# A change to a kernel

A Trainium2 kernel in raw Bass. Each change is traced through the code before it is run; then its result is given, and at the end why.

## The inputs

From the reference program:

~~~python
kernel_name = 'mk_seq_preln_d1_jaxref_r8_2ebc8a'
_drawn_inputs = setup_inputs
def setup_inputs(seed: int=0):
    np.random.seed(seed)
    _w = jnp.asarray
    def _L0_attn_setup():
        import jax, jax.numpy as jnp
        import numpy as np
        HIDDEN = 256
        N_HEADS = 16
        HEAD_DIM = HIDDEN // N_HEADS
        def rotate_half(x):
            x1, x2 = jnp.split(x, 2, axis=-1)
            return jnp.concatenate([-x2, x1], axis=-1)
        key = jax.random.key(seed)
        k0, k1, k2, k3, k4 = jax.random.split(key, 5)
        B, S = (1, 256)
        scale = 1.0 / np.sqrt(HIDDEN)
        return {'hidden_states': jax.random.normal(k0, (B, S, HIDDEN), dtype=jnp.float32), 'Wq': jax.random.normal(k1, (HIDDEN, HIDDEN), dtype=jnp.float32) * scale, 'Wk': jax.random.normal(k2, (HIDDEN, HIDDEN), dtype=jnp.float32) * scale, 'Wv': jax.random.normal(k3, (HIDDEN, HIDDEN), dtype=jnp.float32) * scale, 'Wo': jax.random.normal(k4, (HIDDEN, HIDDEN), dtype=jnp.float32) * scale, 'gate': jnp.zeros((1, N_HEADS, 1, 1), dtype=jnp.float32)}
    _L0_attn_in = _L0_attn_setup()
    def _L0_ffn_setup():
        import jax, jax.numpy as jnp
        import numpy as np
        B, S, D, H = (4, 256, 256, 1024)
        def fwht(x):
            orig_shape = x.shape
            n = orig_shape[-1]
            x = x.reshape(-1, n)
            h = 1
            while h < n:
                xb = x.reshape(-1, n // (2 * h), 2, h)
                a = xb[:, :, 0, :]
                b = xb[:, :, 1, :]
                x = jnp.stack([a + b, a - b], axis=2).reshape(-1, n)
                h *= 2
            scale = jnp.asarray(1.0 / np.sqrt(n), dtype=x.dtype)
            return (x * scale).reshape(orig_shape)
        key = jax.random.key(seed)
        kx, k1, k2, k3 = jax.random.split(key, 4)
        x = jax.random.normal(kx, (B, S, D), dtype=jnp.float32)
        W1 = jax.random.normal(k1, (H, D), dtype=jnp.float32) * (1.0 / np.sqrt(D))
        W2 = jax.random.normal(k2, (D, H), dtype=jnp.float32) * (1.0 / np.sqrt(H))
        W3 = jax.random.normal(k3, (H, D), dtype=jnp.float32) * (1.0 / np.sqrt(D))
        return {'x': x, 'W1': W1, 'W2': W2, 'W3': W3}
    _L0_ffn_in = _L0_ffn_setup()
    _d = {'L0_attn_hidden_states': _L0_attn_in['hidden_states'], 'L0_attn_Wq': _L0_attn_in['Wq'], 'L0_attn_Wk': _L0_attn_in['Wk'], 'L0_attn_Wv': _L0_attn_in['Wv'], 'L0_attn_Wo': _L0_attn_in['Wo'], 'L0_attn_gate': _L0_attn_in['gate'], 'L0_ffn_W1': _L0_ffn_in['W1'], 'L0_ffn_W2': _L0_ffn_in['W2'], 'L0_ffn_W3': _L0_ffn_in['W3']}
    _x0 = _d['L0_attn_hidden_states']
    _d['L0_attn_hidden_states'] = jax.random.normal(jax.random.fold_in(jax.random.key(seed), 1), (4, 256, 256), dtype=_x0.dtype)
    del _x0
    return _d
def setup_inputs(seed=0):
    import zlib
    import numpy as np
    out = dict(_drawn_inputs(seed))
    spreads = {'L0_attn_gate': (0.0, 2.0)}
    factors = {}
    for name, (base, spread) in spreads.items():
        noise = np.random.default_rng([zlib.crc32(name.encode()), seed]).standard_normal(out[name].shape)
        drawn = base * np.exp(spread * noise) if base else spread * noise
        out[name] = jnp.asarray(drawn.astype(out[name].dtype))
    for name, factor in factors.items():
        out[name] = (out[name] * factor).astype(out[name].dtype)
    return out
~~~

## The kernel

This version passes the check below. Parts that the changes do not touch are left out, as marked.

~~~python
from contextlib import ExitStack
import numpy as np
import concourse.bass as bass
from concourse import mybir
F32 = mybir.dt.float32
F32R = mybir.dt.float32r
ALU = mybir.AluOpType
ACT = mybir.ActivationFunctionType
AX = mybir.AxisListType
P = 128
NB, S, D = 4, 256, 256
NH, HD = 16, 16
FF = 1024
TT = S // P
DC = D // P
FC = FF // P
NG = NH // 4
HH = NH // DC
STRIP = 32
VW = HD + 1
MAXROW = 64
EPS = 1e-5
SCALE = HD ** -0.5
C_ID, C_HAD, C_COS, C_SIN, C_MASK = 0, P, 2 * P, 2 * P + S, 2 * P + 2 * S
NCONST = C_MASK + HH
# ... lines 26 to 40 left out
def build(nc, x, wqT, wkT, wvT, woT, gate, w1T, w3T, w2T, const, out):
    with ExitStack() as ctx:
        def sb(name, shape, dt=F32):
            return ctx.enter_context(nc.sbuf_tensor(name, shape, dt))
        def sem(name):
            return ctx.enter_context(nc.semaphore(name))
        def bank(name):
            return ctx.enter_context(nc.psum_tensor(name, [P, 2, 256], F32))
        score_bank = [bank("score_bank0"), bank("score_bank1")]
        exp_bank = [bank("exp_bank0"), bank("exp_bank1")]
        pv_bank = bank("pv_bank")
        misc_bank = [bank("misc_bank0"), bank("misc_bank1")]
        down_bank = bank("down_bank")
        xs = sb("xs", [P, NB, TT, D])
        cst = sb("cst", [P, NCONST])
        ident = cst[:, C_ID:C_ID + P]
# ... lines 57 to 63 left out
        w2_raw = narrow_raw[:, :].rearrange("p (c n) -> p c n", c=FC)
        w2_b = wide_raw[:, 1, :, :].rearrange("p c (k n) -> p (c k) n", n=D)
# ... lines 66 to 70 left out
        w13_hi = sb("w13_hi", [P, 2, DC, FF], F32R)
        w13_lo = sb("w13_lo", [P, 2, DC, FF], F32R)
        w2_hi = sb("w2_hi", [P, FC, D], F32R)
        w2_lo = sb("w2_lo", [P, FC, D], F32R)
        wo = sb("wo", [P, NG, D])
        stats = sb("stats", [P, TT, 6])
        mv = sb("mv", [P, TT, 2])
        var_eps = sb("var_eps", [P, TT])
        rstd = sb("rstd", [P, TT])
        mhalf = sb("mhalf", [P, TT])
        xn = sb("xn", [P, TT, D])
        hT_hi = sb("hT_hi", [P, DC, S], F32R)
        hT_lo = sb("hT_lo", [P, DC, S], F32R)
        h2T_hi = sb("h2T_hi", [P, DC, S], F32R)
        h2T_lo = sb("h2T_lo", [P, DC, S], F32R)
# ... lines 86 to 108 left out
        hid_hi = sb("hid_hi", [P, 3, S], F32R)
        hid_lo = sb("hid_lo", [P, 3, S], F32R)
        parts = nc.dram_tensor("parts", [NB, 2, DC, 2, P, S], F32, kind="Internal").ap()
# ... lines 112 to 118 left out
        (ln_stats, ln_mv, ln_ve, ln_rstd, ln_xn, hT_ps, hT_hi_s, hT_lo_s, h2T_ps, h2T_hi_s, h2T_lo_s) = [
            sem(n) for n in ("ln_stats ln_mv ln_ve ln_rstd ln_xn hT_ps hT_hi_s hT_lo_s h2T_ps h2T_hi_s h2T_lo_s").split()]
# ... lines 121 to 130 left out
        (up_ps, tanh_s, gated_s, hid_s, hid_hi_s, hid_lo_s, down_ps, y_s, y_out) = [sem(n) for n in (
            "up_ps tanh_s gated_s hid_s hid_hi_s hid_lo_s down_ps y_s y_out").split()]
        block = ctx.enter_context(nc.Block())
        ROUNDS = range(-1, NB + 1)
        def chunk(b, c):
            return FC * b + c if 0 <= b < NB else None
        def chunk_bank(n):
            return (exp_bank if n % FC in (7, 0, 1, 2) else score_bank)[n % 2]
        def has(b):
            return 0 <= b < NB
        PIECES = (slice(0, 2), slice(2, 3), slice(3, 4))
        NP = len(PIECES)
        LN_ORDER = []
        LN_ORDER.append((1, 0))
        for r in ROUNDS:
            if has(r - 1):
                LN_ORDER.append((2, r - 1))
            if has(r + 2):
                LN_ORDER.append((1, r + 2))
        LN = {key: n for n, key in enumerate(LN_ORDER)}
        def xn_read(n):
            which, b = LN_ORDER[n]
            return (hT_ps if which == 1 else h2T_ps), b + 1
        @block.sync
        def _(sp):
            def xv(ap, b):
                return ap[b].rearrange("(t p) d -> p t d", p=P)
            sp.dma_start(xs[:, 0], xv(x, 0)).then_inc(x_in[0], 16)
            for m, w in enumerate((wqT, wkT)):
                sp.dma_start(wqkv_raw[:, m], w.rearrange("(c p) n -> p c n", p=P)).then_inc(wqkv_in[m], 16)
            sp.dma_start(xs[:, 1], xv(x, 1)).then_inc(x_in[1], 16)
            for m, w in enumerate((w1T, w3T)):
                sp.dma_start(wide_raw[:, m], w.rearrange("(c p) n -> p c n", p=P)).then_inc(w13_in[m], 16)
            sp.wait_ge(wqkv_hi_s, 3)
            sp.wait_ge(wqkv_lo_s, 3)
            sp.dma_start(w2_raw, w2T.rearrange("(c p) n -> p c n", p=P)).then_inc(w2_in, 16)
            for b in range(2, NB):
                sp.dma_start(xs[:, b], xv(x, b)).then_inc(x_in[b], 16)
            sp.wait_ge(wo_zero, 1)
            for j in range(4):
                sp.dma_start(wo[STRIP * j:STRIP * j + HD, :, :],
                             woT.rearrange("(g j e) n -> j e g n", j=4, e=HD)[j]).then_inc(wo_in, 16)
            def write_parts(b, c):
                for half, (t, ready) in enumerate(((part_hi, part_hi_s), (part_lo, part_lo_s))):
                    sp.wait_ge(ready, DC * b + c + 1)
                    sp.dma_start(parts[b, half, c].rearrange("m p n -> p m n"), t[:, c].bitcast(F32)).then_inc(parts_out[c], 16)
            def load_stacks(b, c):
                sp.wait_ge(parts_out[c], 32 * (b + 1))
                if b == 0:
                    sp.wait_ge(stack_zero, 2)
                else:
                    sp.wait_ge(exp_ps, NH * (b - 1) + HH * (c + 1))
                for m, stack, slots in ((0, q_stack, (0, 1, 0)), (1, k_stack, (0, 0, 1))):
                    for s, half in enumerate(slots):
                        sp.dma_start(stack[HD * s:HD * s + HD, HH * c:HH * c + HH, :].bitcast(F32),
                                     parts[b, half, c, m].rearrange("(h d) n -> d h n", d=HD)).then_inc(stack_in[c], 16)
            def load_max(b):
                sp.wait_ge(nm_lo_s, b + 1)
                sp.dma_start(q_stack[MAXROW + 1:MAXROW + 2, :, :].rearrange("o h (t n) -> o (h t) n", t=TT).bitcast(F32),
                             nmT_lo[:].bitcast(F32)).then_inc(maxrow_in, 16)
            def store(b):
                sp.wait_ge(y_s, b + 1)
                sp.dma_start(xv(out, b), xs[:, b]).then_inc(y_out, 16)
            for r in ROUNDS:
                if has(r + 1):
                    for c in range(DC):
                        write_parts(r + 1, c)
                if has(r):
                    load_max(r)
                if has(r + 1):
                    for c in range(DC):
                        load_stacks(r + 1, c)
                if has(r - 2):
                    store(r - 2)
            store(NB - 1)
            sp.wait_ge(y_out, 16 * NB)
            for c in range(DC):
                sp.wait_ge(parts_out[c], 32 * NB)
        @block.scalar
        def _(act):
# ... lines 211 to 215 left out
            for m in range(3):
                act.wait_ge(wqkv_in[m], 16)
                act.activation(wqkv_hi[:, m], wqkv_raw[:, m], ACT.Copy).then_inc(wqkv_hi_s, 1)
            def evac_hT(b):
                act.wait_ge(hT_ps, b + 1)
                if b >= 1:
                    act.wait_ge(v_ps, b)
                act.activation(hT_hi[:], misc_bank[0][:], ACT.Copy).then_inc(hT_hi_s, 1)
            def split_parts(b, c):
                act.wait_ge(rope_sum, DC * b + c + 1)
                if b >= 1:
                    act.wait_ge(parts_out[c], 32 * b)
                act.activation(part_hi[:, c], roped[:, c], ACT.Copy).then_inc(part_hi_s, 1)
            def evac_v(b):
                act.wait_ge(v_ps, b + 1)
                if b < 2:
                    act.wait_ge(v_const, 4)
                else:
                    act.wait_ge(pv_group, NG * (b - 1))
                act.activation(v_strips[b % 2][:, :, :, 0:HD],
                               misc_bank[0][:].rearrange("p t (h e) -> p t h e", e=HD), ACT.Copy).then_inc(v_sb, 1)
            def exp_elu(b):
                act.wait_ge(neg_s, b + 1)
                act.activation(elu, elu, ACT.Exp).then_inc(elu_s, 1)
            def evac_kfT(b):
                act.wait_ge(kfT_ps, b + 1)
                if b >= 1:
                    act.wait_ge(mem_ps, b)
                act.activation(kfT[:], misc_bank[0][:], ACT.Copy).then_inc(kfT_sb, 1)
            def evac_lin(b, u):
                act.wait_ge(lin_ps, 2 * b + u + 1)
                if b == 0:
                    act.wait_ge(w1_lo_s, 1)
                else:
                    act.wait_ge(comb_s, NP * b)
                act.activation(lin[:, 2 * u:2 * u + 2, :], misc_bank[u][:], ACT.Copy).then_inc(lin_sb, 1)
            def split_max(b):
                act.wait_ge(maxT_ps, b + 1)
                if b >= 1:
                    act.wait_ge(maxrow_in, 32 * b)
                act.activation(nmT_hi[:], pv_bank[0:TT * NH, 0, 0:P], ACT.Copy, scale=-1.0).then_inc(nm_hi_s, 1)
                act.wait_ge(nm_hi_s, b + 1)
                act.dma_start(q_stack[MAXROW:MAXROW + 1, :, :].rearrange("o h (t n) -> o (h t) n", t=TT).bitcast(F32),
                              nmT_hi[:].bitcast(F32)).then_inc(maxrow_in, 16)
            def exp_head(b, h):
                act.wait_ge(exp_ps, NH * b + h + 1)
                if NH * b + h >= 8:
                    act.wait_ge(pv_group, (NH * b + h - 8) // 4 + 1)
                act.activation(prob[:, h % 8], exp_bank[h % 2][:], ACT.Exp, scale=SCALE).then_inc(prob_s, 1)
            def evac_att(b, u):
                gs = PIECES[u]
                act.wait_ge(pv_group, NG * b + gs.stop)
                if b >= 1:
                    act.wait_ge(wo_ps, b)
                src = (pv_bank[:], pv_bank[:, 0:1], misc_bank[1][:, 0:1])[u]
                act.activation(att[:, gs, :], src, ACT.Copy).then_inc(att_sb, 1)
            def evac_h2T(b):
                act.wait_ge(h2T_ps, b + 1)
                if b >= 1:
                    act.wait_ge(up_ps, FC * b)
                act.activation(h2T_hi[:], pv_bank[:], ACT.Copy).then_inc(h2T_hi_s, 1)
            def ffn_tanh(n):
                act.wait_ge(up_ps, n + 1)
                if n == 0:
                    act.wait_ge(w1_lo_s, 1)
                if n >= 3:
                    act.wait_ge(hid_hi_s, n - 2)
                    act.wait_ge(hid_lo_s, n - 2)
                act.activation(ffn_work[n % 3], chunk_bank(n)[:, 0, :], ACT.Tanh, scale=0.5).then_inc(tanh_s, 1)
            def split_hid(n):
                act.wait_ge(hid_s, n + 1)
                if n >= 3:
                    act.wait_ge(down_ps, n - 2)
                act.activation(hid_hi[:, n % 3, :], ffn_work[n % 3], ACT.Copy).then_inc(hid_hi_s, 1)
            def ffn_step(n):
                if n is not None:
                    ffn_tanh(n)
                    if n % FC >= 1:
                        split_hid(n - 1)
            def split_wide(m):
                act.wait_ge(w13_in[m], 16)
                act.activation(w13_hi[:, m], wide_raw[:, m], ACT.Copy).then_inc(w13_hi_s, 1)
            def evac_hadamard(u):
                act.wait_ge(had_ps, u + 1)
                act.activation(w2_raw[:, 2 * u:2 * u + 2, :], exp_bank[u % 2][:], ACT.Copy, scale=1.0 / 64).then_inc(had_sb, 1)
            def split_w2():
                act.wait_ge(fly, 6)
                act.activation(w2_hi[:], w2_b, ACT.Copy).then_inc(w2_hi_s, 1)
            evac_hT(0)
            for m in range(2):
                split_wide(m)
            for r in ROUNDS:
                if has(r + 1):
                    split_parts(r + 1, 0)
                if has(r - 2):
                    ffn_tanh(chunk(r - 2, 7))
                if has(r + 1):
                    split_parts(r + 1, 1)
                if has(r - 2):
                    split_hid(chunk(r - 2, 7))
                if has(r - 1):
                    evac_h2T(r - 1)
# ... lines 318 to 362 left out
        def _(pool):
            pool.memset(mhalf[:], -0.5).then_inc(mhalf_set, 1)
            pool.memset(q_stack[:].bitcast(F32), 0.0).then_inc(stack_zero, 1)
            def ln_power(n):
                if n == 0:
                    pool.wait_ge(mhalf_set, 1)
                pool.wait_ge(ln_ve, n + 1)
                if n >= 1:
                    pool.wait_ge(ln_xn, TT * n)
                pool.tensor_tensor(rstd[:], var_eps[:], mhalf[:], ALU.pow).then_inc(ln_rstd, 1)
            def rope_sums(b, c):
                pool.wait_ge(feat_s, b)
                pool.wait_ge(part_hi_s, DC * b)
                pool.wait_ge(part_lo_s, DC * b)
                pool.wait_ge(rope_prod, 4 * b + 2 * c + 2)
                pool.tensor_tensor(roped[:, c], prod[:, 2 * c], prod[:, 2 * c + 1],
                                   (ALU.subtract, ALU.add)[c]).then_inc(rope_sum, 1)
            def low_parts(b):
                for c in range(DC):
                    pool.wait_ge(part_hi_s, DC * b + c + 1)
                    pool.wait_ge(parts_out[c], 32 * b)
                    pool.tensor_tensor(part_lo[:, c], roped[:, c], part_hi[:, c].bitcast(F32), ALU.subtract).then_inc(part_lo_s, 1)
            def negative_part(b):
                pool.wait_ge(rope_sum, DC * (b + 1))
                pool.tensor_scalar(elu, roped[:], 0.0, None, ALU.min).then_inc(neg_s, 1)
            def hid_low(n):
                if n is None:
                    return
                pool.wait_ge(hid_hi_s, n + 1)
                if n >= 3:
                    pool.wait_ge(down_ps, n - 2)
                pool.tensor_tensor(hid_lo[:, n % 3, :], ffn_work[n % 3], hid_hi[:, n % 3, :].bitcast(F32),
                                   ALU.subtract).then_inc(hid_lo_s, 1)
            def norm_linear(b):
                pool.wait_ge(rden_s, (NP + 1) * b + 1)
                v = lin.rearrange("p g n -> p (g n)")
                pool.tensor_tensor(v, v, rden, ALU.mult).then_inc(norm_lin, 1)
# ... lines 400 to 406 left out
            pool.wait_ge(w13_hi_s, 2)
            pool.tensor_tensor(w13_lo[:, 1], wide_raw[:, 1], w13_hi[:, 1].bitcast(F32), ALU.subtract).then_inc(w3_lo_s, 1)
            for r in range(0, NB + 1):
                if has(r + 1):
                    rope_sums(r + 1, 0)
                if has(r - 1):
                    ln_power(LN[(2, r - 1)])
                if has(r + 1):
                    rope_sums(r + 1, 1)
                hid_low(chunk(r - 2, 7))
                if has(r + 1):
                    low_parts(r + 1)
                    negative_part(r + 1)
                hid_low(chunk(r - 1, 0))
                hid_low(chunk(r - 1, 1))
                for c in range(2, FC if r == NB else FC - 1):
                    hid_low(chunk(r - 1, c))
                    if c == 3 and has(r + 2):
                        ln_power(LN[(1, r + 2)])
                    if c == 4 and has(r):
                        norm_linear(r)
                if r == 0:
                    pool.wait_ge(w2_hi_s, 1)
                    pool.tensor_tensor(w2_lo[:], w2_b, w2_hi[:].bitcast(F32), ALU.subtract).then_inc(w2_lo_s, 1)
        @block.vector
        def _(dve):
            def zeros_and_ones():
                for k in range(2):
                    dve.memset(v_strips[k][:], 0.0).then_inc(v_const, 1)
                dve.memset(mem[:], 0.0).then_inc(mem_zero, 1)
                dve.wait_ge(v_const, 2)
                for k in range(2):
                    dve.memset(v_strips[k][:, :, :, HD:VW], 1.0).then_inc(v_const, 1)
            def ln_statistics(n):
                which, b = LN_ORDER[n]
                if which == 1:
                    dve.wait_ge(x_in[b], 16)
                else:
                    dve.wait_ge(x2_s, b + 1)
                if n >= 1:
                    dve.wait_ge(ln_mv, TT * n)
                for tt in range(TT):
                    dve.bn_stats(stats[:, tt, :], xs[:, b, tt, :]).then_inc(ln_stats, 1)
                if n >= 1:
                    dve.wait_ge(ln_xn, TT * n)
                for tt in range(TT):
                    dve.wait_ge(ln_stats, TT * n + tt + 1)
                    dve.bn_aggr(mv[:, tt, :], stats[:, tt, :]).then_inc(ln_mv, 1)
                dve.wait_ge(ln_mv, TT * (n + 1))
                if n >= 1:
                    dve.wait_ge(ln_rstd, n)
                dve.tensor_scalar(var_eps[:], mv[:, :, 1], EPS, None, ALU.add).then_inc(ln_ve, 1)
            def ln_normalise(n):
                which, b = LN_ORDER[n]
                dve.wait_ge(ln_rstd, n + 1)
                if n >= 1:
                    dve.wait_ge(*xn_read(n - 1))
                for tt in range(TT):
                    dve.tensor_scalar(xn[:, tt, :], xs[:, b, tt, :], mv[:, tt, 0:1], rstd[:, tt:tt + 1],
                                      ALU.subtract, ALU.mult).then_inc(ln_xn, 1)
            def low_hT(b):
                dve.wait_ge(hT_hi_s, b + 1)
                dve.tensor_tensor(hT_lo[:], misc_bank[0][:], hT_hi[:].bitcast(F32), ALU.subtract).then_inc(hT_lo_s, 1)
            def low_h2T(b):
                dve.wait_ge(h2T_hi_s, b + 1)
                dve.tensor_tensor(h2T_lo[:], pv_bank[:], h2T_hi[:].bitcast(F32), ALU.subtract).then_inc(h2T_lo_s, 1)
            def row_maxima(b, heads):
                for h in heads:
                    n = NH * b + h
                    dve.wait_ge(score_ps, n + 1)
                    if h == 0 and b >= 1:
                        dve.wait_ge(maxT_ps, b)
                    dve.tensor_reduce(rowmax[:, h, :], score_bank[h % 2][:], AX.X, ALU.max).then_inc(rowmax_s, 1)
            def rope_product(b, k):
                if b == 0:
                    dve.wait_ge(const_in, 16)
                else:
                    dve.wait_ge(rope_sum, 2 * b)
                    dve.wait_ge(feat_s, b)
                dve.wait_ge(qk_ps, 2 * (b + 1))
                c, table = ((0, cos2), (1, sin2), (1, cos2), (0, sin2))[k]
                dve.tensor_tensor(prod[:, k], misc_bank[c][:], table, ALU.mult).then_inc(rope_prod, 1)
            def first_rope_sum(c):
                dve.wait_ge(rope_prod, 2 * c + 2)
                dve.tensor_tensor(roped[:, c], prod[:, 2 * c], prod[:, 2 * c + 1],
                                  (ALU.subtract, ALU.add)[c]).then_inc(rope_sum, 1)
            def first_low_parts():
                for c in range(DC):
                    dve.wait_ge(part_hi_s, c + 1)
                    dve.tensor_tensor(part_lo[:, c], roped[:, c], part_hi[:, c].bitcast(F32), ALU.subtract).then_inc(part_lo_s, 1)
            def first_negative_part():
                dve.wait_ge(rope_sum, DC)
                dve.tensor_scalar(elu, roped[:], 0.0, None, ALU.min).then_inc(neg_s, 1)
            def features(b):
                dve.wait_ge(elu_s, b + 1)
                if b >= 1:
                    dve.wait_ge(lin_ps, 2 * b)
                dve.scalar_tensor_tensor(out=feat[:].rearrange("p c m n -> p (c m n)"),
                                         in0=roped[:].rearrange("p c m n -> p (c m n)"), scalar=1.0,
                                         in1=elu.rearrange("p c m n -> p (c m n)"),
                                         op0=ALU.add, op1=ALU.max).then_inc(feat_s, 1)
            def memory_strips(b):
                dve.wait_ge(mem_ps, b + 1)
                if b == 0:
                    dve.wait_ge(mem_zero, 1)
                else:
                    dve.wait_ge(lin_ps, 2 * b)
                for c in range(DC):
                    dve.tensor_tensor(mem[:, c, :, 0:VW],
                                      misc_bank[0][:, c, 0:HH * VW].rearrange("p (h e) -> p h e", e=VW),
                                      mask, ALU.mult).then_inc(mem_sb, 1)
            def weights(b, use):
                n = (NP + 1) * b + use
                groups = slice(0, NG) if use == 0 else PIECES[use - 1]
                cols = slice(groups.start * S, groups.stop * S)
                blocks = den_cols[:, cols].rearrange("p (k n) -> p k n", n=STRIP)
                if use == 0:
                    dve.wait_ge(lin_sb, 2 * (b + 1))
                    src = lin
                    if b == 0:
                        dve.wait_ge(gate_s, 3)
                        dve.wait_ge(fly, 6)
                        dve.wait_ge(had_ps, 4)
                    else:
                        dve.wait_ge(ginv_s, n)
                        dve.wait_ge(norm_att, NP * b)
                else:
                    dve.wait_ge(att_sb, NP * b + use)
                    src = att[:, groups, :]
                    dve.wait_ge(inv_s, n)
                dve.transpose(den_cols[:, cols], src.rearrange("p g n -> p (g n)")).then_inc(dencol_s, 1)
                dve.wait_ge(dencol_s, n + 1)
                if n >= 1:
                    dve.wait_ge(ginv_s, n)
                dve.reciprocal(inv[:, groups].rearrange("p g k -> p (g k)"), blocks[:, :, HD]).then_inc(inv_s, 1)
                dve.wait_ge(inv_s, n + 1)
                if n >= 1:
                    dve.wait_ge(rden_s, n)
                gw = gate2[:, 1 if use == 0 else 0, groups]
                width = [P, groups.stop - groups.start, S // STRIP]
                dve.tensor_tensor(ginv[:, groups], inv[:, groups], gw.unsqueeze(2).broadcast_to(width), ALU.mult).then_inc(ginv_s, 1)
                dve.wait_ge(ginv_s, n + 1)
                if use > 0:
                    dve.wait_ge(norm_lin, b + 1)
                full = [P, width[1] * width[2], STRIP]
                dve.transpose(rden[:, cols].rearrange("p (k n) -> p k n", n=STRIP),
                              ginv[:, groups].rearrange("p g k -> p (g k)").unsqueeze(2).broadcast_to(full)).then_inc(rden_s, 1)
            def combine(b, u):
                weights(b, u + 1)
                dve.wait_ge(rden_s, (NP + 1) * b + u + 2)
                gs = PIECES[u]
                piece = att[:, gs, :].rearrange("p g n -> p (g n)")
                dve.tensor_tensor(piece, piece, rden[:, gs.start * S:gs.stop * S], ALU.mult).then_inc(norm_att, 1)
                dve.wait_ge(norm_att, NP * b + u + 1)
                dve.wait_ge(norm_lin, b + 1)
                dve.tensor_tensor(piece, piece, lin[:, gs, :].rearrange("p g n -> p (g n)"), ALU.add).then_inc(comb_s, 1)
            def first_residual(b):
                dve.wait_ge(wo_ps, b + 1)
                dve.tensor_tensor(xs[:, b], xs[:, b], pv_bank[:], ALU.add).then_inc(x2_s, 1)
            def low_max(b):
                dve.wait_ge(nm_hi_s, b + 1)
                if b >= 1:
                    dve.wait_ge(maxrow_in, 32 * b)
                dve.scalar_tensor_tensor(out=nmT_lo[:], in0=pv_bank[0:TT * NH, 0, 0:P], scalar=-1.0,
                                         in1=nmT_hi[:].bitcast(F32), op0=ALU.mult, op1=ALU.subtract).then_inc(nm_lo_s, 1)
            def ffn_gate(n):
                if n is None:
                    return
                work = ffn_work[n % 3]
                dve.wait_ge(tanh_s, n + 1)
                dve.scalar_tensor_tensor(out=work, in0=work, scalar=1.0, in1=chunk_bank(n)[:, 0, :],
                                         op0=ALU.add, op1=ALU.mult).then_inc(gated_s, 1)
                dve.wait_ge(gated_s, n + 1)
                dve.tensor_tensor(work, work, chunk_bank(n)[:, 1, :], ALU.mult).then_inc(hid_s, 1)
            def second_residual(b):
                dve.wait_ge(down_ps, FC * (b + 1))
                dve.wait_ge(ln_xn, TT * (LN[(2, b)] + 1))
                dve.tensor_tensor(xs[:, b], xs[:, b], down_bank[:], ALU.add).then_inc(y_s, 1)
            def gate_weights():
                dve.wait_ge(gate_exp, 1)
                dve.tensor_scalar(gsum[:], gexp[:], 1.0, None, ALU.add).then_inc(gate_s, 1)
                dve.wait_ge(gate_s, 1)
                dve.reciprocal(gate2[:, 1], gsum[:]).then_inc(gate_s, 1)
                dve.wait_ge(gate_s, 2)
                dve.tensor_scalar(gate2[:, 0], gate2[:, 1], -1.0, 1.0, ALU.mult, ALU.add).then_inc(gate_s, 1)
            def butterfly(s):
                if s == 0:
                    dve.wait_ge(had_sb, 4)
                    dve.wait_ge(w3_lo_s, 1)
                else:
                    dve.wait_ge(fly, 2 * s)
                src, dst = ((w2_raw, w2_b), (w2_b, w2_raw), (w2_raw, w2_b))[s]
                i, o = (v.rearrange("p (o k i) n -> p o k (i n)", k=2, i=4 >> s) for v in (src, dst))
                for k, op in enumerate((ALU.add, ALU.subtract)):
                    dve.tensor_tensor(o[:, :, k], i[:, :, 0], i[:, :, 1], op).then_inc(fly, 1)
            zeros_and_ones()
            ln_statistics(0)
            ln_normalise(0)
            for m in range(3):
                dve.wait_ge(wqkv_hi_s, m + 1)
                dve.tensor_tensor(wqkv_lo[:, m], wqkv_raw[:, m], wqkv_hi[:, m].bitcast(F32), ALU.subtract).then_inc(wqkv_lo_s, 1)
                if m == 0:
                    low_hT(0)
            ln_statistics(1)
# ... lines 611 to 613 left out
                first_rope_sum(c)
            first_low_parts()
            ln_normalise(1)
            first_negative_part()
            low_hT(1)
            dve.wait_ge(w13_hi_s, 1)
            dve.tensor_tensor(w13_lo[:, 0], wide_raw[:, 0], w13_hi[:, 0].bitcast(F32), ALU.subtract).then_inc(w1_lo_s, 1)
            gate_weights()
            features(0)
            butterfly(0)
            memory_strips(0)
            row_maxima(0, (0, 1))
            for r in range(0, NB + 1):
                for h in range(NH):
                    if has(r) and h >= 2:
                        row_maxima(r, (h,))
                    if h == 1 and has(r - 1):
                        combine(r - 1, 2)
                    if 3 <= h < 7 and has(r + 1):
                        rope_product(r + 1, h - 3)
                    if h == 4 and has(r - 1):
                        first_residual(r - 1)
                        ln_statistics(LN[(2, r - 1)])
                    if h == 7:
                        ffn_gate(chunk(r - 2, 7))
                    if h == 5 and has(r - 1):
                        ln_normalise(LN[(2, r - 1)])
                    if h == 9 and has(r - 1):
                        low_h2T(r - 1)
                    if h == 12:
                        ffn_gate(chunk(r - 1, 0))
                if has(r):
                    low_max(r)
                ffn_gate(chunk(r - 1, 1))
                ffn_gate(chunk(r - 1, 2))
                if has(r - 2):
                    second_residual(r - 2)
                if has(r + 2):
                    ln_statistics(LN[(1, r + 2)])
                ffn_gate(chunk(r - 1, 3))
                if r == 0:
                    butterfly(1)
                if has(r + 2):
                    ln_normalise(LN[(1, r + 2)])
                if r == 0:
                    butterfly(2)
                ffn_gate(chunk(r - 1, 4))
                if has(r):
                    weights(r, 0)
                if has(r + 1):
                    features(r + 1)
                ffn_gate(chunk(r - 1, 5))
                if has(r + 2):
                    low_hT(r + 2)
                if has(r):
                    combine(r, 0)
                ffn_gate(chunk(r - 1, 6))
                if has(r + 1):
                    row_maxima(r + 1, (0,))
                if has(r):
                    combine(r, 1)
# ... lines 675 to 680 left out
        def _(pe):
            free = {}
            def claim(bank):
                if bank.name in free:
                    pe.wait_ge(*free[bank.name])
                return bank
            def three(out_ap, lhs, rhs, start, stop, **kw):
                pe.matmul(out_ap, lhs[0], rhs[0], start=start, stop=False, **kw)
                pe.matmul(out_ap, lhs[0], rhs[1], start=False, stop=False, **kw)
                return pe.matmul(out_ap, lhs[1], rhs[0], start=False, stop=stop, **kw)
            def transpose_rows(n):
                which, b = LN_ORDER[n]
                done, reader = ((hT_ps, hT_lo_s), (h2T_ps, h2T_lo_s))[which - 1]
                if n == 0:
                    pe.wait_ge(const_in, 16)
                pe.wait_ge(ln_xn, TT * (n + 1))
                bank = claim(misc_bank[0] if which == 1 else pv_bank)
                for c in range(DC):
                    for tt in range(TT):
                        mm = pe.transpose(bank[:, c, tt * P:tt * P + P], xn[:, tt, c * P:c * P + P], ident)
                mm.then_inc(done, 1)
                free[bank.name] = (reader, b + 1)
            def project_qk(b, part):
                if part == 0:
                    pe.wait_ge(hT_hi_s, b + 1)
                    pe.wait_ge(hT_lo_s, b + 1)
                if part < 2 and b == 0:
                    pe.wait_ge(wqkv_hi_s, part + 1)
                    pe.wait_ge(wqkv_lo_s, part + 1)
                c, m = divmod(part, 2)
                bank = claim(misc_bank[c]) if m == 0 else misc_bank[c]
                cols = slice(c * P, c * P + P)
                for k in range(DC):
                    mm = three(bank[:, m, :], (wqkv_hi[:, m, k, cols], wqkv_lo[:, m, k, cols]),
                               (hT_hi[:, k, :], hT_lo[:, k, :]), k == 0, k == DC - 1)
                if m == 1:
                    mm.then_inc(qk_ps, 1)
                free[bank.name] = (rope_prod, 4 * (b + 1))
            def project_v(b, tt):
                if b == 0:
                    pe.wait_ge(wqkv_hi_s, 3)
                    pe.wait_ge(wqkv_lo_s, 3)
                bank = claim(misc_bank[0]) if tt == 0 else misc_bank[0]
                rows = slice(tt * P, tt * P + P)
                for k in range(DC):
                    mm = three(bank[:, tt, :], (hT_hi[:, k, rows], hT_lo[:, k, rows]),
                               (wqkv_hi[:, 2, k, :], wqkv_lo[:, 2, k, :]), k == 0, k == DC - 1)
                if tt == TT - 1:
                    mm.then_inc(v_ps, 1)
                free[bank.name] = (v_sb, b + 1)
            def scores(b, heads):
                for h in heads:
                    if h % HH == 0:
                        pe.wait_ge(stack_in[h // HH], 96 * (b + 1))
                    bank = claim(score_bank[h % 2])
                    for tt in range(TT):
                        mm = pe.matmul(bank[:, tt, :], q_stack[0:MAXROW, h, tt * P:tt * P + P], k_stack[0:MAXROW, h, :],
                                       start=True, stop=True)
                    mm.then_inc(score_ps, 1)
                    free[bank.name] = (rowmax_s, NH * b + h + 1)
            def transpose_max(b):
                pe.wait_ge(rowmax_s, NH * (b + 1))
                bank = claim(pv_bank)
                pe.transpose(bank[0:TT * NH, 0, 0:P], rowmax[:].rearrange("p h t -> p (h t)"), ident).then_inc(maxT_ps, 1)
                free[bank.name] = (nm_lo_s, b + 1)
            def shifted_scores(b, h):
                if h == 0:
                    pe.wait_ge(maxrow_in, 32 * (b + 1))
                bank = claim(exp_bank[h % 2])
                for tt in range(TT):
                    mm = pe.matmul(bank[:, tt, :], k_stack[:, h, tt * P:tt * P + P], q_stack[:, h, :],
                                   start=True, stop=True)
                mm.then_inc(exp_ps, 1)
                free[bank.name] = (prob_s, NH * b + h + 1)
            def product_v(b, g, tt):
# ... lines 756 to 766 left out
                if tt == TT - 1:
                    mm.then_inc(pv_group, 1)
                free[bank.name] = (att_sb, NP * b + (1, 1, 2, 3)[g])
            def transpose_features(b):
                pe.wait_ge(feat_s, b + 1)
                bank = claim(misc_bank[0])
                for tt in range(TT):
                    for c in range(DC):
                        mm = pe.transpose(bank[:, tt, c * P:c * P + P], feat[:, c, 1, tt * P:tt * P + P], ident)
                mm.then_inc(kfT_ps, 1)
                free[bank.name] = (kfT_sb, b + 1)
            def memory(b):
                pe.wait_ge(kfT_sb, b + 1)
                pe.wait_ge(v_sb, b + 1)
                bank = claim(misc_bank[0])
                for c in range(DC):
                    for tt in range(TT):
                        mm = pe.matmul(bank[:, c, 0:HH * VW], kfT[:, tt, c * P:c * P + P],
                                       v_strips[b % 2][:, tt, HH * c:HH * c + HH, 0:VW],
                                       start=(tt == 0), stop=(tt == TT - 1))
                mm.then_inc(mem_ps, 1)
                free[bank.name] = (mem_sb, 2 * (b + 1))
            def read_memory(b, c):
                pe.wait_ge(mem_sb, 2 * (b + 1))
                bank = claim(misc_bank[c])
                for u in range(2):
                    mm = pe.matmul(bank[:, u, :], mem[:, c, 4 * u:4 * u + 4, :].rearrange("p h e -> p (h e)"),
                                   feat[:, c, 0, :], start=True, stop=True)
                mm.then_inc(lin_ps, 1)
                free[bank.name] = (lin_sb, 2 * b + c + 1)
            def project_out(b, g):
                if g == 0 and b == 0:
                    pe.wait_ge(wo_in, 64)
                pe.wait_ge(comb_s, NP * b + (1, 1, 2, 3)[g])
                bank = claim(pv_bank) if g == 0 else pv_bank
                for tt in range(TT):
                    mm = pe.matmul(bank[:, tt, :], att[:, g, tt * P:tt * P + P], wo[:, g, :],
                                   start=(g == 0 and tt == 0), stop=(g == NG - 1), skip_group_check=True)
                if g == NG - 1:
                    mm.then_inc(wo_ps, 1)
                free[bank.name] = (x2_s, b + 1)
            def ffn_up(n, m):
                if n is None:
                    return
                b, c = divmod(n, FC)
                if m == 0 and c == 0:
                    if b == 0:
                        pe.wait_ge(w13_hi_s, 2)
                        pe.wait_ge(w1_lo_s, 1)
                        pe.wait_ge(w3_lo_s, 1)
                    pe.wait_ge(h2T_hi_s, b + 1)
                    pe.wait_ge(h2T_lo_s, b + 1)
                bank = claim(chunk_bank(n)) if m == 0 else chunk_bank(n)
                cols = slice(c * P, c * P + P)
                for k in range(DC):
                    mm = three(bank[:, m, :], (w13_hi[:, m, k, cols], w13_lo[:, m, k, cols]),
                               (h2T_hi[:, k, :], h2T_lo[:, k, :]), k == 0, k == DC - 1)
                if m == 1:
                    mm.then_inc(up_ps, 1)
                free[bank.name] = (hid_s, n + 1)
            def ffn_down(n):
                if n is None:
                    return
                b, c = divmod(n, FC)
                if n == 0:
                    pe.wait_ge(w2_hi_s, 1)
                    pe.wait_ge(w2_lo_s, 1)
                pe.wait_ge(hid_hi_s, n + 1)
                pe.wait_ge(hid_lo_s, n + 1)
                bank = claim(down_bank) if c == 0 else down_bank
                for tt in range(TT):
                    rows = slice(tt * P, tt * P + P)
                    mm = three(bank[:, tt, :], (hid_hi[:, n % 3, rows], hid_lo[:, n % 3, rows]),
                               (w2_hi[:, c, :], w2_lo[:, c, :]), c == 0 and tt == 0, c == FC - 1,
                               skip_group_check=True)
                mm.then_inc(down_ps, 1)
                free[bank.name] = (y_s, b + 1)
            def hadamard(u):
                if u == 0:
                    pe.wait_ge(w2_in, 16)
                bank = claim(exp_bank[u % 2])
                for k in range(2):
                    mm = pe.matmul(bank[:, k, :], had, w2_raw[:, 2 * u + k, :], start=True, stop=True)
                mm.then_inc(had_ps, 1)
                free[bank.name] = (had_sb, u + 1)
            UP_AT = ((),) * 10 + ((0,), (1,), (2,), (3,), (4,), (5,))
            UP_IN_EXP = {0: (4, 0), 1: (4, 1), 3: (5, 0), 4: (5, 1), 8: (6, 0), 11: (6, 1)}
            DOWN_IN_EXP = {2: 2, 7: 3, 12: 4}
            transpose_rows(0)
            for part in range(4):
                project_qk(0, part)
            for tt in range(TT):
                project_v(0, tt)
            transpose_rows(1)
            for u in range(4):
                hadamard(u)
            transpose_features(0)
            memory(0)
            scores(0, (0, 1))
            for r in range(0, NB + 1):
                for h in range(NH):
                    if has(r) and h >= 2:
                        scores(r, (h,))
                    if h < 4 and has(r + 1):
                        project_qk(r + 1, h)
                    if 1 <= h < 5 and has(r - 1):
                        project_out(r - 1, h - 1)
                    if h in (9, 10) and has(r + 1):
                        project_v(r + 1, h - 9)
                    if h == 8 and has(r - 1):
                        transpose_rows(LN[(2, r - 1)])
                    if h in (5, 6):
                        ffn_up(chunk(r - 2, 7), h - 5)
                    if h == 11:
                        ffn_down(chunk(r - 2, 7))
# ... lines 882 to 918 left out
def kernel(L0_attn_hidden_states, L0_attn_Wq, L0_attn_Wk, L0_attn_Wv, L0_attn_Wo, L0_attn_gate,
# ... lines 920 to 922 left out
    def turned(w):
        return np.ascontiguousarray(np.asarray(w).T)
# ... lines 925 to 933 left out
    aps = [nc.dram_tensor(f"in_{n}", a.shape, F32, kind="ExternalInput").ap() for n, a in arrays.items()]
    out = nc.dram_tensor("out_y", (NB, S, D), F32, kind="ExternalOutput").ap()
# ... lines 936 to 939 left out
~~~

## The check

Each version is built for the chip and then run in the instruction-level simulator with its race detector on. The run must end, and the outputs must be finite and agree with the reference within bounds. A version can fail by a data race, a semaphore race, a deadlock, NaN or inf, wrong values, a read of memory that it has not written, or a refusal by the build. The simulator fills memory that was never written with NaN and refuses most reads of bytes that still belong to an earlier tile.

## Change 1, to the kernel above

~~~diff
--- before.py
+++ after.py
@@ -151,6 +151,16 @@
         def xn_read(n):
             which, b = LN_ORDER[n]
             return (hT_ps if which == 1 else h2T_ps), b + 1
+        def butterfly(engine, s):
+            if s == 0:
+                engine.wait_ge(had_sb, 4)
+                engine.wait_ge(w3_lo_s, 1)
+            else:
+                engine.wait_ge(fly, 2 * s)
+            src, dst = ((w2_raw, w2_b), (w2_b, w2_raw), (w2_raw, w2_b))[s]
+            i, o = (v.rearrange("p (o k i) n -> p o k (i n)", k=2, i=4 >> s) for v in (src, dst))
+            for k, op in enumerate((ALU.add, ALU.subtract)):
+                engine.tensor_tensor(o[:, :, k], i[:, :, 0], i[:, :, 1], op).then_inc(fly, 1)
         @block.sync
         def _(sp):
             def xv(ap, b):
@@ -269,6 +279,9 @@
                     act.wait_ge(wo_ps, b)
                 src = (pv_bank[:], pv_bank[:, 0:1], misc_bank[1][:, 0:1])[u]
                 act.activation(att[:, gs, :], src, ACT.Copy).then_inc(att_sb, 1)
+            def evac_x2(b):
+                act.wait_ge(wo_ps, b + 1)
+                act.activation(xs[:, b], pv_bank[:], ACT.Copy).then_inc(x2_s, 1)
             def evac_h2T(b):
                 act.wait_ge(h2T_ps, b + 1)
                 if b >= 1:
@@ -305,6 +318,8 @@
             for m in range(2):
                 split_wide(m)
             for r in ROUNDS:
+                if has(r - 1):
+                    evac_x2(r - 1)
                 if has(r + 1):
                     split_parts(r + 1, 0)
                 if has(r - 2):
@@ -416,6 +431,9 @@
                 hid_low(chunk(r - 2, 7))
                 if has(r + 1):
                     low_parts(r + 1)
+                if r == 0:
+                    butterfly(pool, 0)
+                if has(r + 1):
                     negative_part(r + 1)
                 hid_low(chunk(r - 1, 0))
                 hid_low(chunk(r - 1, 1))
@@ -437,16 +455,20 @@
                 dve.wait_ge(v_const, 2)
                 for k in range(2):
                     dve.memset(v_strips[k][:, :, :, HD:VW], 1.0).then_inc(v_const, 1)
+            def rows(n):
+                which, b = LN_ORDER[n]
+                return xs[:, b] if which == 1 else pv_bank
             def ln_statistics(n):
                 which, b = LN_ORDER[n]
                 if which == 1:
                     dve.wait_ge(x_in[b], 16)
                 else:
-                    dve.wait_ge(x2_s, b + 1)
+                    dve.wait_ge(wo_ps, b + 1)
+                src = rows(n)
                 if n >= 1:
                     dve.wait_ge(ln_mv, TT * n)
                 for tt in range(TT):
-                    dve.bn_stats(stats[:, tt, :], xs[:, b, tt, :]).then_inc(ln_stats, 1)
+                    dve.bn_stats(stats[:, tt, :], src[:, tt, :]).then_inc(ln_stats, 1)
                 if n >= 1:
                     dve.wait_ge(ln_xn, TT * n)
                 for tt in range(TT):
@@ -462,7 +484,7 @@
                 if n >= 1:
                     dve.wait_ge(*xn_read(n - 1))
                 for tt in range(TT):
-                    dve.tensor_scalar(xn[:, tt, :], xs[:, b, tt, :], mv[:, tt, 0:1], rstd[:, tt:tt + 1],
+                    dve.tensor_scalar(xn[:, tt, :], rows(n)[:, tt, :], mv[:, tt, 0:1], rstd[:, tt:tt + 1],
                                       ALU.subtract, ALU.mult).then_inc(ln_xn, 1)
             def low_hT(b):
                 dve.wait_ge(hT_hi_s, b + 1)
@@ -560,9 +582,6 @@
                 dve.wait_ge(norm_att, NP * b + u + 1)
                 dve.wait_ge(norm_lin, b + 1)
                 dve.tensor_tensor(piece, piece, lin[:, gs, :].rearrange("p g n -> p (g n)"), ALU.add).then_inc(comb_s, 1)
-            def first_residual(b):
-                dve.wait_ge(wo_ps, b + 1)
-                dve.tensor_tensor(xs[:, b], xs[:, b], pv_bank[:], ALU.add).then_inc(x2_s, 1)
             def low_max(b):
                 dve.wait_ge(nm_hi_s, b + 1)
                 if b >= 1:
@@ -580,7 +599,7 @@
                 dve.tensor_tensor(work, work, chunk_bank(n)[:, 1, :], ALU.mult).then_inc(hid_s, 1)
             def second_residual(b):
                 dve.wait_ge(down_ps, FC * (b + 1))
-                dve.wait_ge(ln_xn, TT * (LN[(2, b)] + 1))
+                dve.wait_ge(x2_s, b + 1)
                 dve.tensor_tensor(xs[:, b], xs[:, b], down_bank[:], ALU.add).then_inc(y_s, 1)
             def gate_weights():
                 dve.wait_ge(gate_exp, 1)
@@ -589,16 +608,6 @@
                 dve.reciprocal(gate2[:, 1], gsum[:]).then_inc(gate_s, 1)
                 dve.wait_ge(gate_s, 2)
                 dve.tensor_scalar(gate2[:, 0], gate2[:, 1], -1.0, 1.0, ALU.mult, ALU.add).then_inc(gate_s, 1)
-            def butterfly(s):
-                if s == 0:
-                    dve.wait_ge(had_sb, 4)
-                    dve.wait_ge(w3_lo_s, 1)
-                else:
-                    dve.wait_ge(fly, 2 * s)
-                src, dst = ((w2_raw, w2_b), (w2_b, w2_raw), (w2_raw, w2_b))[s]
-                i, o = (v.rearrange("p (o k i) n -> p o k (i n)", k=2, i=4 >> s) for v in (src, dst))
-                for k, op in enumerate((ALU.add, ALU.subtract)):
-                    dve.tensor_tensor(o[:, :, k], i[:, :, 0], i[:, :, 1], op).then_inc(fly, 1)
             zeros_and_ones()
             ln_statistics(0)
             ln_normalise(0)
@@ -620,9 +629,8 @@
             dve.tensor_tensor(w13_lo[:, 0], wide_raw[:, 0], w13_hi[:, 0].bitcast(F32), ALU.subtract).then_inc(w1_lo_s, 1)
             gate_weights()
             features(0)
-            butterfly(0)
+            row_maxima(0, (0, 1))
             memory_strips(0)
-            row_maxima(0, (0, 1))
             for r in range(0, NB + 1):
                 for h in range(NH):
                     if has(r) and h >= 2:
@@ -632,7 +640,6 @@
                     if 3 <= h < 7 and has(r + 1):
                         rope_product(r + 1, h - 3)
                     if h == 4 and has(r - 1):
-                        first_residual(r - 1)
                         ln_statistics(LN[(2, r - 1)])
                     if h == 7:
                         ffn_gate(chunk(r - 2, 7))
@@ -652,11 +659,11 @@
                     ln_statistics(LN[(1, r + 2)])
                 ffn_gate(chunk(r - 1, 3))
                 if r == 0:
-                    butterfly(1)
+                    butterfly(dve, 1)
                 if has(r + 2):
                     ln_normalise(LN[(1, r + 2)])
                 if r == 0:
-                    butterfly(2)
+                    butterfly(dve, 2)
                 ffn_gate(chunk(r - 1, 4))
                 if has(r):
                     weights(r, 0)
@@ -794,14 +801,18 @@
                                    feat[:, c, 0, :], start=True, stop=True)
                 mm.then_inc(lin_ps, 1)
                 free[bank.name] = (lin_sb, 2 * b + c + 1)
+            def residual_in(b):
+                bank = claim(pv_bank)
+                for tt in range(TT):
+                    pe.matmul(bank[:, tt, :], ident, xs[:, b, tt, :], start=(tt == 0), stop=False, skip_group_check=True)
             def project_out(b, g):
                 if g == 0 and b == 0:
                     pe.wait_ge(wo_in, 64)
                 pe.wait_ge(comb_s, NP * b + (1, 1, 2, 3)[g])
-                bank = claim(pv_bank) if g == 0 else pv_bank
+                bank = pv_bank
                 for tt in range(TT):
                     mm = pe.matmul(bank[:, tt, :], att[:, g, tt * P:tt * P + P], wo[:, g, :],
-                                   start=(g == 0 and tt == 0), stop=(g == NG - 1), skip_group_check=True)
+                                   start=False, stop=(g == NG - 1), skip_group_check=True)
                 if g == NG - 1:
                     mm.then_inc(wo_ps, 1)
                 free[bank.name] = (x2_s, b + 1)
@@ -815,12 +826,15 @@
                         pe.wait_ge(w1_lo_s, 1)
                         pe.wait_ge(w3_lo_s, 1)
                     pe.wait_ge(h2T_hi_s, b + 1)
-                    pe.wait_ge(h2T_lo_s, b + 1)
                 bank = claim(chunk_bank(n)) if m == 0 else chunk_bank(n)
                 cols = slice(c * P, c * P + P)
                 for k in range(DC):
-                    mm = three(bank[:, m, :], (w13_hi[:, m, k, cols], w13_lo[:, m, k, cols]),
-                               (h2T_hi[:, k, :], h2T_lo[:, k, :]), k == 0, k == DC - 1)
+                    for w in (w13_hi, w13_lo):
+                        pe.matmul(bank[:, m, :], w[:, m, k, cols], h2T_hi[:, k, :], start=(k == 0 and w is w13_hi), stop=False)
+                if m == 0 and c == 0:
+                    pe.wait_ge(h2T_lo_s, b + 1)
+                for k in range(DC):
+                    mm = pe.matmul(bank[:, m, :], w13_hi[:, m, k, cols], h2T_lo[:, k, :], start=False, stop=(k == DC - 1))
                 if m == 1:
                     mm.then_inc(up_ps, 1)
                 free[bank.name] = (hid_s, n + 1)
@@ -832,13 +846,15 @@
                     pe.wait_ge(w2_hi_s, 1)
                     pe.wait_ge(w2_lo_s, 1)
                 pe.wait_ge(hid_hi_s, n + 1)
-                pe.wait_ge(hid_lo_s, n + 1)
                 bank = claim(down_bank) if c == 0 else down_bank
                 for tt in range(TT):
-                    rows = slice(tt * P, tt * P + P)
-                    mm = three(bank[:, tt, :], (hid_hi[:, n % 3, rows], hid_lo[:, n % 3, rows]),
-                               (w2_hi[:, c, :], w2_lo[:, c, :]), c == 0 and tt == 0, c == FC - 1,
-                               skip_group_check=True)
+                    for w in (w2_hi, w2_lo):
+                        pe.matmul(bank[:, tt, :], hid_hi[:, n % 3, tt * P:tt * P + P], w[:, c, :],
+                                  start=(c == 0 and tt == 0 and w is w2_hi), stop=False, skip_group_check=True)
+                pe.wait_ge(hid_lo_s, n + 1)
+                for tt in range(TT):
+                    mm = pe.matmul(bank[:, tt, :], hid_lo[:, n % 3, tt * P:tt * P + P], w2_hi[:, c, :],
+                                   start=False, stop=(c == FC - 1), skip_group_check=True)
                 mm.then_inc(down_ps, 1)
                 free[bank.name] = (y_s, b + 1)
             def hadamard(u):
@@ -861,14 +877,16 @@
             for u in range(4):
                 hadamard(u)
             transpose_features(0)
+            scores(0, (0, 1))
             memory(0)
-            scores(0, (0, 1))
             for r in range(0, NB + 1):
                 for h in range(NH):
                     if has(r) and h >= 2:
                         scores(r, (h,))
                     if h < 4 and has(r + 1):
                         project_qk(r + 1, h)
+                    if h == 0 and has(r - 1):
+                        residual_in(r - 1)
                     if 1 <= h < 5 and has(r - 1):
                         project_out(r - 1, h - 1)
                     if h in (9, 10) and has(r + 1):
~~~

### Trace

1. Hunks in order.
- `butterfly(engine, s)` becomes shared: `w2_raw`, `w2_b`, semaphores `had_sb`, `w3_lo_s`, `fly`.
- ACT gains `evac_x2(b)`: reads `pv_bank`, writes `xs[:, b]`, increments `x2_s`; it is called first in round r for b = r-1.
- Pool runs `butterfly(pool, 0)` in r = 0, between `low_parts(1)` and `negative_part(1)`.
- DVE `rows(n)`: LayerNorm 2 reads `pv_bank` instead of `xs`, and waits on `wo_ps`.
- `first_residual` is removed; `second_residual` waits on `x2_s` instead of `ln_xn`.
- DVE drops stage 0; `row_maxima(0, (0, 1))` precedes `memory_strips(0)`.
- PE gains `residual_in(b)` on `pv_bank`; `project_out` no longer claims or starts.
- `ffn_up` and `ffn_down` reorder their products and delay the waits on `h2T_lo_s` and `hid_lo_s`.
- PE swaps `scores(0, (0, 1))` and `memory(0)`.

2. Does the split butterfly leave `fly` ambiguous? Pool's two operations raise it 0 to 2. DVE `butterfly(dve, 1)` waits `fly` 2, so it adds 3 and 4 only after both; stage 2 waits 4 and adds 5 and 6. `split_w2` and `weights(0, 0)` wait 6. No other increment can meet those waits.

3. Are stage 0's bytes ready on Pool? `had_sb` 4 covers ACT's writes of `w2_raw`. `w2_b` lies in `wide_raw[:, 1]`, whose readers are `split_wide(1)` and Pool's `w13_lo[:, 1]`. `pool.wait_ge(w13_hi_s, 2)` and `w3_lo_s` 1 cover both. Stage 1 overwrites `w2_raw` after `fly` 2, so Pool's reads are finished. All operands are fp32 in SBUF, legal for Pool.

4. Can Pool and DVE block each other there? Pool first needs `rope_prod` 8, from DVE r = 0, h = 3 to 6, and `part_hi_s` 4 from ACT's round 0. DVE does not need `fly` 2 until after `ln_statistics(LN[(1, 2)])`. Nothing printed in Pool's path up to its stage 0 needs stage 1. ACT's `evac_hadamard` calls are in left-out lines; the hadamard matmuls themselves still come before the moved scores.

5. Does `scores(0, (0, 1))` before `memory(0)` wait on anything memory produces? It needs `stack_in[0]` 96: the part writes, `stack_zero` 2 and six DMAs. `first_low_parts` already precedes DVE's `row_maxima`. Bank claims are for `score_bank`, first used here. `memory_strips(0)` still precedes DVE's round 0. No cycle is seen.

6. Does `residual_in` compute the right sum? At r = 1, h = 0, b = 0, `claim(pv_bank)` meets `att_sb` 2, the evacuation of the group-2 piece from `pv_bank`. The bank is [128, 2, 256] fp32, exactly 2 KiB. tt = 0 has `start=True`, clearing the bank's bits; tt = 1 has `start=False`, finds clear bits and overwrites. `ident.T @ xs[:, b, tt, :]` gives tokens by D, the layout of `att.T @ wo`. All project_out matmuls then add. The Trainium skill's PSUM page gives this per-element rule. Between h = 0 and h = 4 the printed PE lines send no other write to `pv_bank`.

7. Is `xs[:, b]` loaded and free when it is touched? DVE waited `x_in[b]` before LayerNorm 1, and PE waited the resulting `ln_xn` in `transpose_rows`. ACT overwrites `xs[:, b]` after `wo_ps` b+1, carried by the last project_out matmul; matmuls complete in order, so residual_in's reads are done. `second_residual` waits `x2_s` b+1, ordering its read behind ACT. LayerNorm 2 no longer reads `xs`, so dropping `ln_xn` leaves no hazard there.

8. Can `evac_x2(r-1)` at the head of ACT's round deadlock? It needs `wo_ps` r, hence `comb_s` 3r, hence `evac_att(r-1, 2)`. The printed head of the round ends in `evac_h2T(r-1)`, which in the passing kernel already depended on that evacuation, and no `evac_att` stands between; it therefore belongs to the preceding round. PE's h = 0 to 4 needs hT splits and stacks made earlier, plus DVE row maxima. At r = 4 only b = 3 remains in PE's h = 0 to 4, with no scores. No cycle follows.

9. Is `pv_bank` safe between `wo_ps` and the next PE write? `transpose_rows` at h = 8 waits `ln_xn` for this LayerNorm, so DVE's reads are finished, and claims `x2_s` b+1, so ACT's read is finished. PE is ordered behind both readers.

10. Are the two readers ordered with each other? ACT: `act.wait_ge(wo_ps, b + 1)`, then `act.activation(xs[:, b], pv_bank[:], ACT.Copy)`. DVE: `dve.wait_ge(wo_ps, b + 1)`, then `dve.bn_stats(stats[:, tt, :], src[:, tt, :])` with `src = pv_bank`. At r = 1 both wait for `wo_ps` 1. ACT reads all 512 columns on 128 partitions; DVE reads tt = 0 and then tt = 1 of the same bank and quadrants. No DVE wait before `bn_stats` names `x2_s`; the old `x2_s` wait was removed. ACT waits nothing from this LayerNorm.

11. Might other waits separate them by accident? DVE's `ln_mv` wait is its own earlier count. Its next waits are `ln_xn`, `ln_stats`, `ln_rstd` and `xn_read(n-1)`, none raised by `evac_x2`. `ln_normalise` reads `pv_bank` again at h = 5, again without `x2_s`. In r = 2, 3 and 4 it is the same pair with `wo_ps` 2, 3 and 4.

12. Does read against read matter? The Trainium skill's PSUM page says any two different engines on one bank and quadrant at once collide, a ScalarE read with a VectorE read included, and that colliding readers mostly get wrong data. The other printed ACT and DVE pairs on one bank are chained: `low_hT` waits `hT_hi_s`, `low_h2T` waits `h2T_hi_s`, `low_max` waits `nm_hi_s`, `ffn_gate` waits `tanh_s`. This new pair has no such link. Whether the detector reports a pair of pure reads is not settled by the code.

13. Does the `ffn_up` reorder hold? For each m the first hi product starts; the two lo-weight products follow without `h2T_lo`; `h2T_lo_s` b+1 is met before the first `h2T_lo` read at m = 0, c = 0, and PE keeps that order later. m = 1's start clears the bits of a finished m = 0 group. The stop sits on the last product.

14. `ffn_down`: c = 0, tt = 0 with `w2_hi` alone starts; tt = 1 overwrites clear bits. `hid_lo_s` n+1 precedes the `hid_lo` products, and `down_ps` still rides on the last one, so hid slots n % 3 are not reused early.

15. Is LayerNorm 2 legal from PSUM? `bn_stats` has one PSUM input, and `tensor_scalar` has one plus pointer scalars in SBUF; one PSUM tensor input is allowed.

16. Weighing: arithmetic, semaphores and queues close. The one open place is step 10, ACT's copy and DVE's statistics reading `pv_bank` with nothing between them, both released by the same increment. A bank conflict is the forecast, first met at r = 1; if two reads are not counted as a conflict, the version should pass.

Verdict before the run: it fails with a data race (chance of passing: 45 in 100).

### Result

The version failed with a data race.

~~~text
PsumBankConflict: PSUM bank conflict (core 0): DVE READ(pv_bank) and the earlier Activation READ(pv_bank) both use PSUM bank 4, partitions 0-31, and nothing orders them: the earlier instruction is Activation instruction #51 and engine DVE is only synchronized with Activation instructions through #49.
Prior Instruction I-300 : ACT Activation wait:S[wo_ps]>=1 out=[dt.float32@xs_set:[[2048, 128], [1, 512]]] in=[dt.float32@pv_bank_set:[[512, 128], [1, 512]], 0, 1, 0] func=ActivationFunctionType.Copy  update:S[x2_s]++1
Current Instruction I-1211 : DVE BNStats wait:S[ln_mv]>=6 out=[dt.float32@stats_set:[[12, 128], [1, 6]]] in=[dt.float32@pv_bank_set:[[512, 128], [1, 256]]]  update:S[ln_stats]++1
~~~

## Trying a fix

Step 10 found it: Activation I-300 is `evac_x2(0)`, released by `wo_ps` 1; DVE I-1211 is the first LayerNorm 2 `bn_stats`, both in `pv_bank`, bank 4. DVE knows Activation only through #49, not #51. Waiting on `x2_s` supplies the order and covers the later `ln_normalise` reads.

~~~diff
--- before.py
+++ after.py
@@ -464,5 +464,5 @@
                     dve.wait_ge(x_in[b], 16)
                 else:
-                    dve.wait_ge(wo_ps, b + 1)
+                    dve.wait_ge(x2_s, b + 1)
                 src = rows(n)
                 if n >= 1:
~~~

Count b+1 of `x2_s` follows Activation's copy, which itself waited for `wo_ps` b+1, so DVE is ordered behind both engines. Activation's next printed read of the bank waits for `h2T_ps`, behind `ln_xn`. The copy needs nothing from this LayerNorm, so no cycle appears. The remaining risk is a fault after round 1's statistics, in the reordered FFN products or the PSUM residual sum, that the early stop hid; their printed counts close. Chance of passing: 85 in 100.

The patched version passed the check.

The run confirms that `x2_s` supplies the missing order for both `bn_stats` and `ln_normalise`, and no later fault showed; the patched version was not run on a chip. The patch cures the fault. It gives up the freedom to start the statistics before Activation's copy ends. `evac_x2` could instead wait for the LayerNorm's `ln_xn` count; no run tested that order. No run tested the butterfly move, the PSUM residual or the reordered products alone.

## Why change 1 failed

The deciding rule is in the Trainium skill's PSUM page: two different engines on one bank and quadrant at once collide, reads against reads included. On a chip that is an error, status 1004, with mostly wrong data when the accesses overlap; whether these two would overlap was not run. Before the change DVE alone read this sum from the bank, in `first_residual`, and LayerNorm 2 read `xs`.

The trace in hindsight. The forecast named the real cause, though its chance of 45 in 100 left passing nearly as likely. Step 10 decided it, and step 11 rightly ruled out accidental ordering and found the second exposed read in `ln_normalise`. Step 12 left open whether "the detector reports a pair of pure reads"; the message settles that it does. The `evac_att` calls are in left-out lines, but step 8 placed them soundly from the printed head of the round and the passing kernel. Step 4 rested partly on the unseen `evac_hadamard` calls. The patched version passed with the butterfly move, the `residual_in` seeding and the reordered products left as they were, which agrees with steps 2 to 7, 13 and 14 in the simulator only.

To carry over. When a consumer is moved from an SBUF copy to the PSUM bank itself, check that it is ordered against every other engine's reads and writes in the same bank and 32-partition quadrants: two engines released by the same semaphore increment can collide even when both only read.
